# A change to a kernel

A Trainium2 kernel in raw Bass. Each change is traced through the code before it is run; then its result is given, and at the end why.

## The inputs

From the reference program:

~~~python
kernel_name = 'mk_xattn_ffn_d2_seqx_r8_a045a7'
~~~

The reference program's inputs, by name, type and shape:

~~~text
x: float32 [4, 256, 512]
ctx_4096: float32 [4, 1601, 512]
L0_xattn_Wq: float32 [512, 4096]
L0_xattn_Wk: float32 [512, 512]
L0_xattn_Wv: float32 [512, 512]
L0_xattn_Wo: float32 [4096, 512]
L0_ffn_gate_w: float32 [513, 3]
L0_ffn_gate_b: float32 [3]
L0_ffn_w1: float32 [3, 512, 512]
L0_ffn_b1: float32 [3, 512]
L0_ffn_w2: float32 [3, 512, 512]
L0_ffn_b2: float32 [3, 512]
L1_xattn_Wq_w: float32 [512, 512]
L1_xattn_Wq_b: float32 [512]
L1_xattn_Wk_w: float32 [512, 512]
L1_xattn_Wk_b: float32 [512]
L1_xattn_fn_w: float32 [512]
L1_xattn_qn_w: float32 [512]
L1_xattn_kn_w: float32 [512]
L1_ffn_gate_w: float32 [16, 512]
L1_ffn_w_gate_up: float32 [16, 256, 512]
L1_ffn_w_down: float32 [16, 512, 128]
L1_ffn_shared_w_gate_up: float32 [1024, 512]
L1_ffn_shared_w_down: float32 [512, 512]
~~~

## The kernel

This version passes the check below. Parts that the changes do not touch are left out, as marked.

~~~python
import math
from contextlib import ExitStack
import concourse.bass as bass
from concourse import mybir
F32 = mybir.dt.float32
F32R = mybir.dt.float32r
ALU = mybir.AluOpType
ACT = mybir.ActivationFunctionType
AX = mybir.AxisListType
P = 128
def new_semaphore(nc, held, name):
    held.append(nc.alloc_semaphore(name=name))
    return held[-1]
PRIMED = 1
def prime(nc, semaphores):
    for semaphore in semaphores:
        nc.gpsimd.sem_inc(semaphore, PRIMED)
def release(nc, held):
    nc.clear_and_free_semaphores(list(held))
    nc.all_engine_barrier()
    held.clear()
def tile_statistics(dve, stats, x_tile, tile, done):
    dve.bn_stats(stats[:, bass.ds(tile, 1), :].rearrange("p a s -> p (a s)"), x_tile).then_inc(done, 1)
def norm_block(nc, held, x_res, xn, stats, eps, name, load_from=None, constants=None, prefetch=None):
    tiles = x_res.shape[1]
    with ExitStack() as ctx:
        sb = lambda n, s, d=F32: ctx.enter_context(nc.sbuf_tensor(f"{name}_{n}", s, d))
        sem = lambda n: new_semaphore(nc, held, f"{name}_{n}")
        mean_var = sb("mean_var", [P, tiles, 2])
        var_eps = sb("var_eps", [P, tiles])
        deviation = sb("deviation", [P, tiles])
        inverse = sb("inverse", [P, tiles])
        shift = sb("shift", [P, tiles])
        x_loaded = [sem(f"x_loaded{t}") for t in range(tiles)] if load_from is not None else None
        zeroed, constants_ready = sem("zeroed"), sem("constants_ready")
        stats_done, mean_done, var_done = sem("stats_done"), sem("mean_done"), sem("var_done")
        deviation_done, inverse_done, shift_done, normed = (sem(n) for n in ("deviation_done", "inverse_done", "shift_done", "normed"))
        block = ctx.enter_context(nc.Block())
        if load_from is not None:
            rows = load_from.rearrange("b (t p) d -> (b t) p d", p=P)
            @block.sync
            def _(sp):
                for t in range(tiles):
                    sp.dma_start(x_res[:, t, :], rows[t]).then_inc(x_loaded[t], 16)
            @block.gpsimd
            def _(pool):
                ident, ones = constants
                pool.memset(ident[:, :], 0.0).then_inc(zeroed, 1)
                pool.memset(ones[:, :], 1.0).then_inc(constants_ready, 1)
                pool.wait_ge(zeroed, 1)
                pool.affine_select(out=ident[:, :], in_=ident[:, :], compare_op=ALU.not_equal, fill=1.0,
                                   base=0, pattern=[[-1, P]], channel_multiplier=1).then_inc(constants_ready, 1)
        if prefetch is not None:
            block.sync(prefetch)
        @block.vector
        def _(dve):
            if x_loaded:
                for t in range(tiles):
                    dve.wait_ge(x_loaded[t], 16)
                    dve.bn_stats(stats[:, t, :], x_res[:, t, :]).then_inc(stats_done, 1)
            for t in range(tiles):
                if x_loaded:
                    dve.wait_ge(stats_done, t + 1)
                dve.bn_aggr(mean_var[:, t, :], stats[:, t, :]).then_inc(mean_done, 1)
            dve.wait_ge(mean_done, tiles)
            dve.tensor_scalar(var_eps[:, :], mean_var[:, :, 1], eps, None, ALU.add).then_inc(var_done, 1)
            dve.wait_ge(deviation_done, 1)
            dve.reciprocal(inverse[:, :], deviation[:, :]).then_inc(inverse_done, 1)
            dve.wait_ge(inverse_done, 1)
            dve.scalar_tensor_tensor(shift[:, :], mean_var[:, :, 0], -1.0, inverse[:, :], ALU.mult, ALU.mult).then_inc(shift_done, 1)
            for t in range(0, tiles, 2):
                dve.tensor_scalar(xn[:, t, :], x_res[:, t, :], mean_var[:, t, 0:1], inverse[:, t:t + 1],
                                  ALU.subtract, ALU.mult).then_inc(normed, 1)
        @block.scalar
        def _(act):
            act.wait_ge(var_done, 1)
            act.activation(deviation[:, :], var_eps[:, :], ACT.Sqrt).then_inc(deviation_done, 1)
            act.wait_ge(shift_done, 1)
            for t in range(1, tiles, 2):
                act.activation(xn[:, t, :], x_res[:, t, :], ACT.Identity, scale=inverse[:, t:t + 1],
                               bias=shift[:, t:t + 1]).then_inc(normed, 1)
def split_projections(nc, held, x, ctx_in, wq, wk, wv, wo, x_res, xn, ident, ones, k_all, v_all, q_all, wo_all, first_loads):
    B, CTX, D = ctx_in.shape
    TILES = x_res.shape[1]
    TOK = TILES * P // B
    DC = D // P
    HD = P
    KVH = wk.shape[1] // HD
    HEADS = wq.shape[1] // HD
    WIDTH = k_all.shape[3] // 2
# ... lines 91 to 97 stand in the diff
    jobs_of = lambda q: KVH + tiles_of(q)
    FIRST_TILE = [sum(tiles_of(i) for i in range(q)) for q in range(len(CHUNKS) + 1)]
    FIRST_JOB = [sum(jobs_of(i) for i in range(q)) for q in range(len(CHUNKS) + 1)]
    CTX_TILES, KV_JOBS = FIRST_TILE[CTX_CHUNKS], FIRST_JOB[len(CHUNKS)]
    QC = len(CHUNKS) - CTX_CHUNKS
    JOBS = KV_JOBS + QC * HEADS
    rows_of = lambda q, t: min(P, CHUNKS[q][2] - P * t)
# ... lines 105 to 111 stand in the diff
        mean_var, var_eps = sb("mean_var", [P, TILES, 2]), sb("var_eps", [P, TILES])
        deviation, inverse = sb("deviation", [P, TILES]), sb("inverse", [P, TILES])
        x_stats = sb("x_stats", [P, TILES, 6])
        stage = sb("stage", [P, STAGES, D])
        hid_hi, hid_lo = sb("hid_hi", [P, 2, DC, N], F32R), sb("hid_lo", [P, 2, DC, N], F32R)
        w_hi, w_lo = sb("w_hi", [P, 2 * DC, N], F32R), sb("w_lo", [P, 2 * DC, N], F32R)
        w_raw = xn
        out = sb("out", [P, BANKS, 2 * N], F32R)
        raw = sb("raw", [P, RAW, N])
        split = sb("split", [P, WHL, 2, N], F32R)
        ps_t = ctx.enter_context(nc.psum_tensor("p_ps_t", [P, TP, N], F32))
        ps_j = ctx.enter_context(nc.psum_tensor("p_ps_j", [P, BANKS, N], F32))
        zeroed, constants_ready = sem("zeroed"), sem("constants_ready")
        x_loaded = [sem(f"x_loaded{t}") for t in range(TILES)]
        stats_done, mean_done, var_done = sem("stats_done"), sem("mean_done"), sem("var_done")
        deviation_done, inverse_done, latents_done = sem("deviation_done"), sem("inverse_done"), sem("latents_done")
        stage_loaded = [sem(f"stage_loaded{i}") for i in range(STAGES)]
        w_loaded = [sem(f"w_loaded{i}") for i in range(2 * DC)]
        w_hi_done, w_done = sem("w_hi_done"), sem("w_done")
        hid_ps, hid_hi_done, hid_done = sem("hid_ps"), sem("hid_hi_done"), sem("hid_done")
        job_ps, job_hi_done, job_done = sem("job_ps"), sem("job_hi_done"), sem("job_done")
        stored = [sem(f"stored{i}") for i in range(BANKS)]
        raw_loaded = [sem(f"raw_loaded{i}") for i in range(RAW)]
        split_hi_done, split_done = sem("split_hi_done"), sem("split_done")
        split_stored = [sem(f"split_stored{i}") for i in range(WHL)]
        block = ctx.enter_context(nc.Block())
        w_rows = [w.rearrange("(c p) n -> p c n", p=P) for w in (wk, wv)]
        wq_v = wq.rearrange("(c p) n -> p c n", p=P)
        x_rows = x.rearrange("b (t p) d -> (b t) p d", p=P)
        half_bank = lambda n: n % BANKS
        @block.sync
        def _(sp):
            def load_w(i):
                sp.dma_start(w_raw[:, i, :], w_rows[i // DC][:, i % DC, :]).then_inc(w_loaded[i], 16)
            def load_tile(q, t):
                tile = FIRST_TILE[q] + t
                b, c, _ = CHUNKS[q]
                if tile >= STAGES:
                    sp.wait_ge(hid_ps, tile - STAGES + 1)
                n = rows_of(q, t)
                sp.dma_start(stage[0:n, tile % STAGES, :], ctx_in[b, c + P * t:c + P * t + n, :]
                             ).then_inc(stage_loaded[tile % STAGES], 16)
            def load_weight(w):
                if w >= RAW:
                    sp.wait_ge(split_done, w - RAW + 1)
                if w < HEADS:
                    sp.dma_start(raw[:, w % RAW, :], wo[HD * w:HD * (w + 1), :]).then_inc(raw_loaded[w % RAW], 16)
                else:
                    h = w - HEADS
                    sp.dma_start(raw[:, w % RAW, :].rearrange("p (c n) -> p c n", c=DC), wq_v[:, :, HD * h:HD * (h + 1)]
                                 ).then_inc(raw_loaded[w % RAW], 16)
            def store_weight(w):
                sp.wait_ge(split_done, w + 1)
                sp.dma_start(wo_all[w], split[:, w % WHL, :, :].bitcast(F32).rearrange("p h n -> p (h n)")
                             ).then_inc(split_stored[w % WHL], 16)
            def store_job(n, dst, src):
                sp.wait_ge(job_done, n + 1)
                sp.dma_start(dst, src.bitcast(F32)).then_inc(stored[n % BANKS], 16)
            def store_keys(q, g):
                b, c, m = CHUNKS[q]
                n = FIRST_JOB[q] + g
                bank = out[:, n % BANKS, :]
                if c is None:
                    store_job(n, k_all[g, :, b:b + PER, :].rearrange("p b (h k) -> p (b h) k", h=2)[:, :, 0:TOK],
                              bank.rearrange("p (a k) -> p a k", a=2 * PER))
                else:
                    k0 = TOK + c
                    store_job(n, k_all[g, :, b, :].rearrange("p (h k) -> p h k", h=2)[:, :, k0:k0 + even(m)],
                              bank.rearrange("p (h k) -> p h k", h=2)[:, :, 0:even(m)])
            def store_values(q, t):
                b, c, _ = CHUNKS[q]
                n, rows = FIRST_JOB[q] + KVH + t, rows_of(q, t)
                if c is None:
                    b, k0 = b + t * P // TOK, t * P % TOK
                else:
                    k0 = TOK + c + P * t
                store_job(n, v_all[b, k0:k0 + rows].rearrange("r g d -> r (g d)"), out[0:rows, n % BANKS, :])
            def store_queries(h, m):
                n = KV_JOBS + QC * h + m
                store_job(n, q_all[h, :, PER * m:PER * (m + 1), :].rearrange("p b k -> p (b k)"), out[:, n % BANKS, :])
            load_tile(0, 0)
            for i in range(DC):
                load_w(i)
            for t in range(1, tiles_of(0)):
                load_tile(0, t)
            for i in range(DC, 2 * DC):
                load_w(i)
            for t in range(tiles_of(1)):
                load_tile(1, t)
            for w in range(RAW):
                load_weight(w)
            for t in range(TILES):
                sp.dma_start(x_res[:, t, :], x_rows[t]).then_inc(x_loaded[t], 16)
            for q in range(len(CHUNKS)):
                for j in range(jobs_of(q)):
                    n = FIRST_JOB[q] + j
                    if j < KVH:
                        store_keys(q, j)
                    else:
                        store_values(q, j - KVH)
                    if q + 2 < CTX_CHUNKS:
                        for t in range(tiles_of(q + 2)):
                            if j == min(spread(q) * t + 1, jobs_of(q) - 1):
                                load_tile(q + 2, t)
                    for w in range(HEADS):
                        if n == WO_JOB(w) + 2:
                            store_weight(w)
                            load_weight(w + RAW)
            for h in range(HEADS):
                if HEADS + h + RAW < 2 * HEADS:
                    load_weight(HEADS + h + RAW)
                for m in range(QC):
                    store_queries(h, m)
                if h == 3:
                    for i in range(BANKS):
# ... lines 227 to 233 stand in the diff
        def _(pool):
            pool.memset(ident[:, :], 0.0).then_inc(zeroed, 1)
            pool.memset(ones[:, :], 1.0).then_inc(constants_ready, 1)
            pool.wait_ge(zeroed, 1)
            pool.affine_select(out=ident[:, :], in_=ident[:, :], compare_op=ALU.not_equal, fill=1.0,
                               base=0, pattern=[[-1, P]], channel_multiplier=1).then_inc(constants_ready, 1)
            for w in range(2 * HEADS):
                pool.wait_ge(split_hi_done, w + 1)
                pool.tensor_tensor(split[:, w % WHL, 1, :], raw[:, w % RAW, :], split[:, w % WHL, 0, :].bitcast(F32),
                                   ALU.subtract).then_inc(split_done, 1)
        @block.tensor
        def _(pe):
            def twelve(o, s_hi, s_lo, m_hi, m_lo):
                for c in range(DC):
                    pe.matmul(o, s_hi(c), m_hi(c), start=c == 0, stop=False)
                    pe.matmul(o, s_hi(c), m_lo(c), start=False, stop=False)
                    mm = pe.matmul(o, s_lo(c), m_hi(c), start=False, stop=c == DC - 1)
                return mm
            def transpose_tile(q, t):
                tile, n = FIRST_TILE[q] + t, rows_of(q, t)
                if tile < CTX_TILES:
                    pe.wait_ge(stage_loaded[tile % STAGES], 16 * (tile // STAGES + 1))
                else:
                    pe.wait_ge(latents_done, tile - CTX_TILES + 1)
                if tile >= TP:
                    pe.wait_ge(hid_done, tile - TP + 1)
                for c in range(DC):
                    tr = pe.transpose(ps_t[:, tile % TP, c * P:c * P + n], stage[0:n, tile % STAGES, c * P:(c + 1) * P], ident[0:n, 0:n])
                tr.then_inc(hid_ps, 1)
            def bank_free(n):
                if n >= BANKS:
                    pe.wait_ge(job_done, n - BANKS + 1)
            def keys(q, g):
                n, a, m = FIRST_JOB[q] + g, q % 2, even(CHUNKS[q][2])
                if g == 0:
                    pe.wait_ge(hid_done, FIRST_TILE[q + 1])
                    if q == 0:
                        pe.wait_ge(w_done, DC)
                bank_free(n)
                twelve(ps_j[:, n % BANKS, 0:m], lambda c: w_hi[:, c, HD * g:HD * (g + 1)], lambda c: w_lo[:, c, HD * g:HD * (g + 1)],
                       lambda c: hid_hi[:, a, c, 0:m], lambda c: hid_lo[:, a, c, 0:m]).then_inc(job_ps, 1)
            def values(q, t):
                n, a, rows, c0 = FIRST_JOB[q] + KVH + t, q % 2, even(rows_of(q, t)), P * t
                if q == 0 and t == 0:
                    pe.wait_ge(w_done, 2 * DC)
                bank_free(n)
                twelve(ps_j[0:rows, n % BANKS, :], lambda c: hid_hi[:, a, c, c0:c0 + rows], lambda c: hid_lo[:, a, c, c0:c0 + rows],
                       lambda c: w_hi[:, DC + c, :], lambda c: w_lo[:, DC + c, :]).then_inc(job_ps, 1)
            def queries(h, m):
                n, s = KV_JOBS + QC * h + m, (HEADS + h) % WHL
                if m == 0:
                    pe.wait_ge(split_done, HEADS + h + 1)
                bank_free(n)
                twelve(ps_j[:, n % BANKS, :], lambda c: split[:, s, 0, HD * c:HD * (c + 1)], lambda c: split[:, s, 1, HD * c:HD * (c + 1)],
                       lambda c: hid_hi[:, m, c, :], lambda c: hid_lo[:, m, c, :]).then_inc(job_ps, 1)
            pe.wait_ge(constants_ready, 2)
            for t in range(tiles_of(0)):
                transpose_tile(0, t)
            for q in range(len(CHUNKS)):
                for j in range(jobs_of(q)):
                    if q + 1 < len(CHUNKS):
                        for t in range(tiles_of(q + 1)):
                            if j == spread(q) * t:
                                transpose_tile(q + 1, t)
                    if j < KVH:
                        keys(q, j)
                    else:
                        values(q, j - KVH)
            for h in range(HEADS):
                for m in range(QC):
                    queries(h, m)
        def job_views(n, part):
            bank, ps = out[:, n % BANKS, :], ps_j[:, n % BANKS, :]
            if n >= KV_JOBS:
                q, j = CTX_CHUNKS, 0
            else:
                q = max(i for i in range(len(CHUNKS)) if FIRST_JOB[i] <= n)
                j = n - FIRST_JOB[q]
            if j >= KVH:
                rows = even(rows_of(q, j - KVH))
                return (bank.rearrange("p (g h d) -> p g h d", g=KVH, h=2)[0:rows, :, part, :],
                        ps.rearrange("p (g d) -> p g d", g=KVH)[0:rows])
            if CHUNKS[q][1] is None:
                return (bank.rearrange("p (b h k) -> p b h k", b=PER, h=2)[:, :, part, :],
                        ps.rearrange("p (b k) -> p b k", b=PER))
            m = even(CHUNKS[q][2])
            return bank[:, N * part:N * part + m], ps[:, 0:m]
        @block.scalar
        def _(act):
            def tile_high(q, t):
                tile, n = FIRST_TILE[q] + t, rows_of(q, t)
                act.wait_ge(hid_ps, tile + 1)
                if q >= 2:
                    act.wait_ge(job_ps, FIRST_JOB[q - 1])
                act.activation(hid_hi[:, q % 2, :, P * t:P * t + n],
                               ps_t[:, tile % TP, :].rearrange("p (c n) -> p c n", c=DC)[:, :, 0:n], ACT.Copy).then_inc(hid_hi_done, 1)
            def job_high(n):
                act.wait_ge(job_ps, n + 1)
                if n >= BANKS:
                    act.wait_ge(stored[n % BANKS], 16 * (n // BANKS))
                hi, ps = job_views(n, 0)
                act.activation(hi, ps, ACT.Copy).then_inc(job_hi_done, 1)
            def weight_high(w):
                act.wait_ge(raw_loaded[w % RAW], 16 * (w // RAW + 1))
                if w >= HEADS + WHL:
                    act.wait_ge(job_ps, KV_JOBS + QC * (w - WHL - HEADS + 1))
                elif w >= WHL:
                    act.wait_ge(split_stored[w % WHL], 16 * (w // WHL))
                act.activation(split[:, w % WHL, 0, :], raw[:, w % RAW, :], ACT.Copy).then_inc(split_hi_done, 1)
            def w_high(i):
                act.wait_ge(w_loaded[i], 16)
                act.activation(w_hi[:, i, :], w_raw[:, i, :], ACT.Copy).then_inc(w_hi_done, 1)
            tile_high(0, 0)
            for i in range(DC):
                w_high(i)
            for t in range(1, tiles_of(0)):
                tile_high(0, t)
            for i in range(DC, 2 * DC):
                w_high(i)
            for q in range(len(CHUNKS)):
                for j in range(jobs_of(q)):
                    n = FIRST_JOB[q] + j
                    if q + 1 < len(CHUNKS):
                        for t in range(tiles_of(q + 1)):
# ... lines 358 to 364 stand in the diff
                        if n == WO_JOB(w):
                            weight_high(w)
                    if n >= KV_JOBS - 2:
                        weight_high(HEADS + n - (KV_JOBS - 2))
            for h in range(HEADS):
                job_high(KV_JOBS + QC * h)
                if h + 2 < HEADS:
                    weight_high(HEADS + h + 2)
                job_high(KV_JOBS + QC * h + 1)
        @block.vector
        def _(dve):
            def moments(t):
                dve.wait_ge(x_loaded[t], 16)
                dve.bn_stats(x_stats[:, t, :], x_res[:, t, :]).then_inc(stats_done, 1)
                dve.wait_ge(stats_done, t + 1)
                dve.bn_aggr(mean_var[:, t, :], x_stats[:, t, :]).then_inc(mean_done, 1)
            def variances():
                dve.wait_ge(mean_done, TILES)
                dve.tensor_scalar(var_eps[:, :], mean_var[:, :, 1], 1e-5, None, ALU.add).then_inc(var_done, 1)
            def inverses():
                dve.wait_ge(deviation_done, 1)
                dve.reciprocal(inverse[:, :], deviation[:, :]).then_inc(inverse_done, 1)
                dve.wait_ge(inverse_done, 1)
            def latents(i):
                tile = CTX_TILES + i
                dve.wait_ge(hid_ps, tile - STAGES + 1)
                dve.tensor_scalar(stage[:, tile % STAGES, :], x_res[:, i, :], mean_var[:, i, 0:1], inverse[:, i:i + 1],
                                  ALU.subtract, ALU.mult).then_inc(latents_done, 1)
            def tile_low(q, t):
                tile, n = FIRST_TILE[q] + t, rows_of(q, t)
                dve.wait_ge(hid_hi_done, tile + 1)
                dve.tensor_tensor(hid_lo[:, q % 2, :, P * t:P * t + n],
                                  ps_t[:, tile % TP, :].rearrange("p (c n) -> p c n", c=DC)[:, :, 0:n],
                                  hid_hi[:, q % 2, :, P * t:P * t + n].bitcast(F32), ALU.subtract).then_inc(hid_done, 1)
            def job_low(n):
                dve.wait_ge(job_hi_done, n + 1)
                hi, ps = job_views(n, 0)
                dve.tensor_tensor(job_views(n, 1)[0], ps, hi.bitcast(F32), ALU.subtract).then_inc(job_done, 1)
            def w_low(i):
                dve.wait_ge(w_hi_done, i + 1)
                dve.tensor_tensor(w_lo[:, i, :], w_raw[:, i, :], w_hi[:, i, :].bitcast(F32), ALU.subtract).then_inc(w_done, 1)
            tile_low(0, 0)
            for i in range(DC):
                w_low(i)
            for t in range(1, tiles_of(0)):
                tile_low(0, t)
            for i in range(DC, 2 * DC):
                w_low(i)
            for q in range(len(CHUNKS)):
                for j in range(jobs_of(q)):
                    n = FIRST_JOB[q] + j
                    if q + 1 < len(CHUNKS):
                        for t in range(tiles_of(q + 1)):
                            if j == spread(q) * t:
                                if q + 1 >= CTX_CHUNKS:
# ... lines 420 to 430 stand in the diff
def grouped_attention_block(nc, held, x, ctx_in, wq, wk, wv, wo, x_res, xn, stats, ident, ones):
    B, CTX, D = ctx_in.shape
    TOK = x_res.shape[1] * P // B
    QT = TOK // P
    HD = P
    KVH = wk.shape[1] // HD
    HPG = wq.shape[1] // HD // KVH
    HEADS = KVH * HPG
    UNITS = B * HEADS
    KEYS = TOK + CTX
    WIDTH = KEYS + KEYS % 2
    BANK = 512
    CHUNKS = [(c, min(BANK, WIDTH - c)) for c in range(0, WIDTH, BANK)]
    HALVES = [(0, 2 * BANK), (2 * BANK, KEYS)]
    SCALE = 1.0 / math.sqrt(HD)
    SQ = 32
    RUNS = P // SQ
    RUN = 480
    BLOCKS = RUN // SQ
    RUN_KEYS = [min(RUN, KEYS - RUN * c) for c in range(RUNS)]
    block_rows = lambda k: max(SQ * c + min(SQ, n - SQ * k) for c, n in enumerate(RUN_KEYS) if n > SQ * k)
    PAIRS = -(-BLOCKS // 2)
    pair_blocks = lambda p: min(2, BLOCKS - 2 * p)
    RING = 4
    KPIECES, VPIECES = 4, RUNS + 1
    PIECE = 2 * WIDTH // KPIECES
    assert QT == 2 and len(CHUNKS) == 4 and HPG == 8 and RUN_KEYS == [480, 480, 480, 417] and PAIRS == 8
    assert [block_rows(k) for k in range(BLOCKS)] == [P] * 13 + [97, 96] and WIDTH % 2 == 0
    with ExitStack() as ctx:
        sb = lambda n, s, d=F32: ctx.enter_context(nc.sbuf_tensor(f"a_{n}", s, d))
        sem = lambda n: new_semaphore(nc, held, f"a_{n}")
        dram = lambda n, s: nc.dram_tensor(f"a_{n}", s, F32).ap()
        k_all, v_all = dram("k_all", [KVH, P, B, 2 * WIDTH]), dram("v_all", [B, KEYS, KVH, 2 * HD])
        q_all, wo_all = dram("q_all", [HEADS, P, B, 2 * TOK]), dram("wo_all", [HEADS, P, 2 * D])
        k_buf, v_buf = [sb("k_buf0", [P, 2 * WIDTH], F32R)], [sb("v_buf0", [P, BLOCKS, 2 * HD], F32R)]
        q_buf, wo_buf = sb("q_buf", [P, 2, 2, TOK], F32R), sb("wo_buf", [P, 2, 2, D], F32R)
        k_loaded, v_loaded = [sem(f"k_loaded{a}") for a in range(2)], [sem(f"v_loaded{a}") for a in range(2)]
        q_loaded, wo_loaded = [sem(f"q_loaded{a}") for a in range(2)], [sem(f"wo_loaded{a}") for a in range(2)]
        def batch_of(t, b):
            return t[:, bass.ds(b, 1)].rearrange("p o n -> p (o n)")
        def load_keys(sp, b, g, a, i):
            sp.dma_start(k_buf[a][:, PIECE * i:PIECE * (i + 1)].bitcast(F32), batch_of(k_all[g], b)[:, PIECE * i:PIECE * (i + 1)]
                         ).then_inc(k_loaded[a], 16)
        def load_values(sp, b, g, a, c):
            keys_of = v_all[bass.ds(b, 1)].rearrange("o k g d -> (o k) g d")
            if c < RUNS:
                whole = RUN_KEYS[c] // SQ
                sp.dma_start(v_buf[a][SQ * c:SQ * (c + 1), 0:whole, :].bitcast(F32),
                             keys_of[RUN * c:RUN * c + SQ * whole, g, :].rearrange("(k i) d -> i k d", i=SQ)
                             ).then_inc(v_loaded[a], 16)
            else:
                whole = RUN_KEYS[-1] // SQ
                rest = RUN_KEYS[-1] % SQ
                sp.dma_start(v_buf[a][P - SQ:P - SQ + rest, whole, :].bitcast(F32), keys_of[KEYS - rest:KEYS, g, :]
                             ).then_inc(v_loaded[a], 16)
        def load_queries(sp, b, h):
            sp.dma_start(q_buf[:, h % 2, :, :].bitcast(F32).rearrange("p h n -> p (h n)"), batch_of(q_all[h], b)
                         ).then_inc(q_loaded[h % 2], 16)
# ... lines 489 to 502 stand in the diff
        probs = [sb(f"probs{j}", [P, KEYS]) for j in range(QT)]
        traded_odd = sb("traded", [P, RUNS, QT, RUN])
        traded_even = xn[:, :, :].rearrange("p t d -> p (t d)")[:, 0:QT * RUNS * RUN].rearrange("p (g j r) -> p g j r", j=QT, g=RUNS)
        traded = [traded_even, traded_odd[:, :, :, :]]
        turned = sb("turned", [P, RING, 2, TOK])
        pt_hi, pt_lo = sb("pt_hi", [P, RING, 2, TOK], F32R), sb("pt_lo", [P, RING, 2, TOK], F32R)
        inv_wide, o_scaled = sb("inv_wide", [P, TOK]), sb("o_scaled", [P, TOK])
        o_hi, o_lo = sb("o_hi", [P, TOK], F32R), sb("o_lo", [P, TOK], F32R)
        half_max, neg_max = sb("half_max", [P, 2]), sb("neg_max", [P, QT])
        half_sum, row_sum, row_inv = sb("half_sum", [P, 2, QT, 2]), sb("row_sum", [P, QT]), sb("row_inv", [P, QT])
        ps_s = ctx.enter_context(nc.psum_tensor("a_ps_s", [P, 4, BANK], F32))
        ps_y = ctx.enter_context(nc.psum_tensor("a_ps_y", [P, QT, BANK], F32))
        ps_o = ctx.enter_context(nc.psum_tensor("a_ps_o", [P, BANK], F32))
        ps_i = ctx.enter_context(nc.psum_tensor("a_ps_i", [P, BANK], F32))
        s_flat = ps_s[:, :, :].rearrange("p c n -> p (c n)")
        edge_zeroed = sem("edge_zeroed")
        s_ps, max_done, neg_max_done, probs_done = sem("s_ps"), sem("max_done"), sem("neg_max_done"), sem("probs_done")
        sum_done, inv_done, inv_ps, wide_done = sem("sum_done"), sem("inv_done"), sem("inv_ps"), sem("wide_done")
        trade_done = [[sem(f"trade_done{j}{half}") for half in range(2)] for j in range(QT)]
        turn_done, pt_hi_done, pt_done, pv_ps = sem("turn_done"), sem("pt_hi_done"), sem("pt_done"), sem("pv_ps")
        scale_done, o_hi_done, o_done = sem("scale_done"), sem("o_hi_done"), sem("o_done")
        y_ps, y_added, stats_done = sem("y_ps"), sem("y_added"), sem("stats_done")
        TRADE = 32
        block = ctx.enter_context(nc.Block())
        def wait(engine, done, count):
            if not isinstance(count, int) or count > 0:
                engine.wait_ge(done, count)
        class Unit:
            def __init__(self, b, r):
                self.b, self.r, self.n = b, r, b * HEADS + r
                self.live = not isinstance(b, int) or 0 <= self.n < UNITS
                self.head, self.batch = r % HEADS, b + r // HEADS
                self.first_of_group, self.first_of_batch = self.head % HPG == 0, self.head == 0
                self.a = r % 2
                self.use = b * (HEADS // 2) + r // 2
                self.group_a, self.group_use = (r // HPG) % 2, b * (KVH // 2) + r // (2 * HPG)
        def run(engine, step, steps):
            for r in range(HEADS):
                step(0, r)
            with engine.Fori(1, B) as b:
                for r in range(HEADS):
                    step(b, r)
            for r in range(steps):
                step(B, r)
        @block.sync
        def _(sp):
            def trade(u, j, half):
                if not u.live:
                    return
                wait(sp, probs_done, 4 * u.n + 2 * j + half + 1)
                if j == 0 and half == 0:
                    wait(sp, turn_done, PAIRS * (u.n - 1))
                for c in (2 * half, 2 * half + 1):
                    n = RUN_KEYS[c]
                    sp.dma_start(traded[u.a][SQ * c:SQ * (c + 1), :, j, 0:n], probs[j][:, RUN * c:RUN * c + n]
                                 ).then_inc(trade_done[j][half], 16)
            def queries(u):
                if u.live and u.n >= 2:
                    sp.wait_ge(s_ps, 4 * (u.n - 1))
                    load_queries(sp, u.batch, u.head)
            def output_weights(u):
                if u.live and u.n >= 2:
                    sp.wait_ge(y_ps, u.n - 1)
                    load_output_weights(sp, u.head)
            def piece(u):
                if not u.live or isinstance(u.n, int) and u.n < HPG:
                    return
                i = u.head % HPG
                if i < KPIECES:
                    if i == 0:
                        wait(sp, s_ps, 4 * (u.n - HPG))
                    load_keys(sp, u.batch, u.head // HPG, u.group_a, i)
                else:
                    if i == KPIECES:
                        wait(sp, pv_ps, PAIRS * (u.n - KPIECES - HPG))
                    load_values(sp, u.batch, u.head // HPG, u.group_a, i - KPIECES)
                    if i == HPG - 1:
                        load_values(sp, u.batch, u.head // HPG, u.group_a, i - KPIECES + 1)
            def step(b, r):
                v = Unit(b, r - 8)
# ... lines 583 to 612 left out
        def _(pe):
# ... lines 614 to 617 left out
            def scores(u, j, half):
                if not u.live:
                    return
                if j == 0 and half == 0:
                    pe.wait_ge(q_loaded[u.a], 16 * (u.use + 1))
                    if u.first_of_group:
                        pe.wait_ge(k_loaded[u.group_a], 16 * KPIECES * (u.group_use + 1))
                wait(pe, probs_done, 4 * u.n + 2 * j + half - 1)
                k = k_buf[u.group_a]
                for c in (2 * half, 2 * half + 1):
                    c0, n = CHUNKS[c]
# ... lines 629 to 631 left out
            def weigh_values(u, lo, hi):
# ... lines 633 to 635 left out
                for p in range(lo, hi):
                    pe.wait_ge(pt_done, PAIRS * u.n + p + 1)
                    if p == 0:
                        wait(pe, scale_done, u.n)
                        if u.first_of_group:
                            pe.wait_ge(v_loaded[u.group_a], 16 * VPIECES * (u.group_use + 1))
# ... lines 642 to 822 left out
def softmax_rows(dve, chain, scores, logits, row, row2, exp_wait, max_done):
    E = logits.shape[2]
# ... lines 825 to 841 left out
def gated_experts_block(nc, held, gate_w, gate_b, w1, b1, w2, b2, x_res, xn, stats, ident, ones, batches):
    TILES, D = x_res.shape[1], x_res.shape[2]
    E, _, F = w1.shape
    DC, FC = D // P, F // P
# ... lines 846 to 848 left out
    BANK = 512
# ... lines 850 to 854 left out
    assert E == len(FUNCTIONS) and TPB == 2 and VISION <= P and PIECES == STEPS and D == BANK and F == BANK
    with ExitStack() as ctx:
# ... lines 857 to 878 left out
        part, share = rest, hit
# ... lines 880 to 1038 left out
        def _(dve):
# ... lines 1040 to 1079 left out
            def shares():
                dve.wait_ge(choices_ps, 1)
                for b in range(batches):
                    tiles = slice(TPB * b, TPB * (b + 1))
                    pick = lambda i: choices[:, b, i, :].unsqueeze(1).to_broadcast([P, TPB, E])
                    chain.link(dve.tensor_tensor(part[:, tiles, :], pick(0), wide(best[:, tiles], E), ALU.mult))
                    chain.link(dve.tensor_tensor(share[:, tiles, :], pick(1), wide(runner[:, tiles], E), ALU.mult))
                    chain.link(dve.tensor_tensor(share[:, tiles, :], share[:, tiles, :], part[:, tiles, :], ALU.add))
# ... lines 1088 to 1115 left out
def normed_attention_block(nc, held, ctx_in, wq, bq, wk, bk, fn_w, qn_w, kn_w, x_res, xn, stats, ident, ones):
    B, CTX, D = ctx_in.shape
    TILES = x_res.shape[1]
    QT = TILES // B
    TOK = QT * P
    DC = D // P
    KT = -(-CTX // P)
    LAST = CTX - (KT - 1) * P
    WIDTH = CTX + CTX % 2
    BANK = 512
    CHUNKS = [(c, min(BANK, WIDTH - c)) for c in range(0, WIDTH, BANK)]
    HALVES = [(0, 2 * BANK), (2 * BANK, CTX)]
# ... lines 1128 to 1138 left out
    assert len(CHUNKS) == 4 and D == BANK and QT == 2 and GROUPS == 4 and LAST < P and KT % 2 == 1 and STEPS % 2 == 0
    with ExitStack() as ctx:
# ... lines 1141 to 1165 left out
        queries = xn[:, :, :].rearrange("p t d -> p (t d)").rearrange("p (b n) -> p b n", b=B)
# ... lines 1167 to 1200 left out
        def _(sp):
# ... lines 1202 to 1207 left out
            with sp.Fori(0, B) as b:
# ... lines 1209 to 1214 left out
                for t in range(RING):
                    load_tile((b + 1) % B, t)
        @block.gpsimd
        def _(pool):
# ... lines 1219 to 1222 left out
            with pool.Fori(0, B) as b:
# ... lines 1224 to 1234 left out
        def _(pe):
# ... lines 1236 to 1275 left out
            for i in range(B):
                if i + 1 < B:
# ... lines 1278 to 1285 left out
            sum_query_squares(B - 1)
# ... lines 1287 to 1289 left out
            pe.wait_ge(q_kept, DC * B)
            pe.wait_ge(q_root, 1)
            with pe.Fori(0, B) as b:
# ... lines 1293 to 1312 left out
                for s in range(STEPS):
# ... lines 1314 to 1316 left out
                    for f in range(DC):
                        if s:
                            pe.wait_ge(k_done, DC * (STEPS * b + s - 1) + f + 1)
                        elif f == 0:
# ... lines 1321 to 1326 left out
                def scores(j):
                    for half in range(2):
                        if j:
                            pe.wait_ge(s_scaled, PRIMED + 2 * QT * b + half + 1)
                        for ch in (2 * half, 2 * half + 1):
                            c0, n = CHUNKS[ch]
# ... lines 1333 to 1378 left out
        def _(act):
            def weights_hi(n):
                act.wait_ge(w_ps, n + 1)
                if n == DC:
                    act.wait_ge(qp_ps, DC * B)
# ... lines 1384 to 1397 left out
            for i in range(B):
                if i + 1 < B:
# ... lines 1400 to 1406 left out
            act.wait_ge(qs_ps, B)
# ... lines 1408 to 1423 left out
            with act.Fori(0, B) as b:
# ... lines 1425 to 1490 left out
        def _(dve):
# ... lines 1492 to 1512 left out
            for i in range(B):
                if i + 1 < B:
# ... lines 1515 to 1535 left out
            with dve.Fori(0, B) as b:
# ... lines 1537 to 1620 left out
def routed_experts_block(nc, held, gate_w, w_gate_up, w_down, shared_gate_up, shared_down, x_res, xn, ident, ones, out):
    TILES, D = x_res.shape[1], x_res.shape[2]
    E, I2, _ = w_gate_up.shape
    I = I2 // 2
    SHARED = shared_down.shape[1] // I
    N = E + SHARED
    DC = D // P
    BANK = 512
# ... lines 1629 to 1631 left out
    assert TILES == 8 and I == P and D == BANK and TC == 2 and E % 2 == 0 and SHARED % 2 == 0
    with ExitStack() as ctx:
# ... lines 1634 to 1649 left out
        share = sb("share", [P, TILES, N])
# ... lines 1651 to 1666 left out
        def _(sp):
# ... lines 1668 to 1686 left out
            for t in range(TILES):
                sp.wait_ge(added, TILES * (N - 1) + t + 1)
# ... lines 1689 to 1691 left out
        def _(pool):
            pool.iota(ramp[:, :], pattern=[[-1, E]], base=E, channel_multiplier=0,
                      allow_small_or_imprecise_dtypes=True).then_inc(pads_set, 1)
            pool.memset(share[:, :, E:N], 1.0).then_inc(pads_set, 1)
        @block.tensor
        def _(pe):
# ... lines 1698 to 1723 left out
            def down(n, last, a, t):
# ... lines 1725 to 1731 left out
                elif last is not None:
# ... lines 1733 to 1735 left out
            def expert(last, n, a, pair, following=True):
                for slot in range(TC * 4):
# ... lines 1738 to 1740 left out
                    elif last is not None:
# ... lines 1742 to 1769 left out
            with pe.Fori(0, N // 2 - 1) as i:
                expert(2 * i, 2 * i + 1, 1, i + 1)
                expert(2 * i + 1, 2 * i + 2, 0, i + 1)
            expert(N - 2, N - 1, 1, None, following=False)
            for t in range(2, TILES):
                down(N - 1, None, 1, t)
        @block.scalar
        def _(act):
# ... lines 1778 to 1784 left out
            def hidden(n, last, tc):
# ... lines 1786 to 1788 left out
                elif last is not None:
# ... lines 1790 to 1794 left out
                elif last is not None:
# ... lines 1796 to 1820 left out
            with act.Fori(0, N // 2 - 1) as i:
                expert(2 * i, 2 * i + 1, 1)
                expert(2 * i + 1, 2 * i + 2, 0)
            expert(N - 2, N - 1, 1, following=False)
            hidden(N - 1, None, 1)
        @block.vector
        def _(dve):
# ... lines 1828 to 1842 left out
            def add(n, last, t):
# ... lines 1844 to 1846 left out
                elif last is not None:
# ... lines 1848 to 1898 left out
            with dve.Fori(0, N // 2 - 1) as i:
                expert(2 * i, 2 * i + 1, 1)
                expert(2 * i + 1, 2 * i + 2, 0)
            expert(N - 2, N - 1, 1, following=False)
            product(N - 1, 1)
            add(N - 1, None, 2)
            product_lo(N - 1, 1)
            for t in range(3, TILES):
                add(N - 1, None, t)
def layers(nc, x, ctx_4096, L0_xattn_Wq, L0_xattn_Wk, L0_xattn_Wv, L0_xattn_Wo, L0_ffn_gate_w, L0_ffn_gate_b, L0_ffn_w1,
# ... lines 1909 to 1911 left out
    B, S, D = x.shape
    held = []
    with ExitStack() as ctx:
        sb = lambda n, s: ctx.enter_context(nc.sbuf_tensor(n, s, F32))
        x_res, xn = sb("x_res", [P, B * S // P, D]), sb("xn", [P, B * S // P, D])
        stats = sb("stats", [P, B * S // P, 6])
# ... lines 1918 to 1921 left out
        gated_experts_block(nc, held, L0_ffn_gate_w, L0_ffn_gate_b, L0_ffn_w1, L0_ffn_b1, L0_ffn_w2, L0_ffn_b2, x_res, xn, stats, ident,
                            ones, B)
# ... lines 1924 to 1947 left out
~~~

## The check

Each version is built for the chip and then run in the instruction-level simulator with its race detector on. The run must end, and the outputs must be finite and agree with the reference within bounds. A version can fail by a data race, a semaphore race, a deadlock, NaN or inf, wrong values, a read of memory that it has not written, or a refusal by the build. The simulator fills memory that was never written with NaN and refuses most reads of bytes that still belong to an earlier tile.

## Change 1, to the kernel above

~~~diff
--- before.py
+++ after.py
@@ -91,7 +91,8 @@
     N = 512
     STAGES, TP, BANKS, RAW, WHL = 4, 2, 4, 3, 3
     PER = N // TOK
-    CHUNKS = [(b, c, min(N, CTX - c)) for b in range(B) for c in range(0, CTX, N)]
+    STEP = CTX // (4 * P) * P
+    CHUNKS = [(b, STEP * c, STEP if c < 3 else CTX - 3 * STEP) for b in range(B) for c in range(4)]
     CTX_CHUNKS = len(CHUNKS)
     CHUNKS += [(PER * m, None, N) for m in range(B // PER)]
     tiles_of = lambda q: -(-CHUNKS[q][2] // P)
@@ -105,7 +106,7 @@
     even = lambda n: n + n % 2
     spread = lambda q: jobs_of(q) // 4
     WO_JOB = lambda w: 8 + 3 * w
-    assert CTX_TILES % STAGES == 0 and DC * N == 4 * P * DC and QC == 2 and CTX_CHUNKS % 2 == 0 and KV_JOBS % BANKS == 0
+    assert CTX_TILES % STAGES == 0 and CTX - 3 * STEP <= N and DC * N == 4 * P * DC and QC == 2 and CTX_CHUNKS % 2 == 0 and KV_JOBS % BANKS == 0
     with ExitStack() as ctx:
         sb = lambda n, s, d=F32: ctx.enter_context(nc.sbuf_tensor(f"p_{n}", s, d))
         sem = lambda n: new_semaphore(nc, held, f"p_{n}")
@@ -227,7 +228,8 @@
                         sp.wait_ge(stored[i], 16 * (KV_JOBS // BANKS + 1))
                     for i in range(WHL):
                         sp.wait_ge(split_stored[i], 16 * len(range(i, HEADS, WHL)))
-                    first_loads(sp)
+                if h >= 3:
+                    first_loads(sp, h - 3)
             for i in range(BANKS):
                 sp.wait_ge(stored[i], 16 * (JOBS // BANKS))
         @block.gpsimd
@@ -358,7 +360,7 @@
                             if j == spread(q) * t:
                                 tile_high(q + 1, t)
                     job_high(n)
-                    if n == FIRST_JOB[3]:
+                    if n == FIRST_JOB[5]:
                         act.wait_ge(var_done, 1)
                         act.activation(deviation[:, :], var_eps[:, :], ACT.Sqrt).then_inc(deviation_done, 1)
                     for w in range(HEADS):
@@ -420,11 +422,11 @@
                                     latents(FIRST_TILE[q + 1] + t - CTX_TILES)
                                 tile_low(q + 1, t)
                     job_low(n)
-                    if q == 1:
+                    if q == 3:
                         moments(j)
-                    if n == FIRST_JOB[2]:
+                    if n == FIRST_JOB[4]:
                         variances()
-                    if n == FIRST_JOB[4]:
+                    if n == FIRST_JOB[6]:
                         inverses()
             for n in range(KV_JOBS, JOBS):
                 job_low(n)
@@ -489,14 +491,14 @@
         def load_output_weights(sp, h):
             sp.dma_start(wo_buf[:, h % 2, :, :].bitcast(F32).rearrange("p h n -> p (h n)"), wo_all[h]
                          ).then_inc(wo_loaded[h % 2], 16)
-        def first_loads(sp):
-            for i in range(KPIECES):
+        def first_loads(sp, i):
+            if i < KPIECES:
                 load_keys(sp, 0, 0, 0, i)
-            for c in range(VPIECES):
-                load_values(sp, 0, 0, 0, c)
-            for h in range(2):
-                load_queries(sp, 0, h)
-                load_output_weights(sp, h)
+            elif i < KPIECES + VPIECES:
+                load_values(sp, 0, 0, 0, i - KPIECES)
+            elif i < KPIECES + VPIECES + 2:
+                load_queries(sp, 0, i - KPIECES - VPIECES)
+                load_output_weights(sp, i - KPIECES - VPIECES)
         split_projections(nc, held, x, ctx_in, wq, wk, wv, wo, x_res, xn, ident, ones, k_all, v_all, q_all, wo_all, first_loads)
         k_buf.append(sb("k_buf1", [P, 2 * WIDTH], F32R))
         v_buf.append(sb("v_buf1", [P, BLOCKS, 2 * HD], F32R))
~~~

### Trace

**1. The diff, hunk by hunk.**
- Hunk 1: `CHUNKS` changes from cuts of 512 to `STEP`-sized cuts. It feeds every tile and job index, the widths in `hid_hi`, `hid_lo`, `ps_j` and `out`, and the DRAM slices of `k_all` and `v_all`.
- Hunk 2: the assert gains `CTX - 3 * STEP <= N`.
- Hunk 3: `first_loads(sp)` at `h == 3` becomes `first_loads(sp, h - 3)` for each `h >= 3`.
- Hunk 4: the Sqrt on the scalar engine moves from `FIRST_JOB[3]` to `FIRST_JOB[5]`.
- Hunk 5: `moments` moves from q 1 to q 3, `variances` to `FIRST_JOB[4]`, `inverses` to `FIRST_JOB[6]`.
- Hunk 6: `first_loads` issues one piece per call, with `k_loaded`, `v_loaded`, `q_loaded`, `wo_loaded`.

**2. Numbers.** `RUN_KEYS == [480, 480, 480, 417]` sums to KEYS = 1857. QT = 2 gives TOK = 256, so CTX = 1601 and WIDTH = 1858. TILES = 8 gives B = 4. D = 512, DC = 4, KVH = 4, HEADS = 32.
Old widths per batch were 512, 512, 512, 65, with tiles 4, 4, 4, 1 and jobs 8, 8, 8, 5. STEP = 1601 // 512 * 128 = 384. New widths are 384, 384, 384, 449, with tiles 3, 3, 3, 4 and jobs 7, 7, 7, 8. Both give CTX_TILES = 52 and KV_JOBS = 4·29 + 16 = 132. JOBS = 196. 449 <= 512, and the asserts on 52, 16 and 132 hold.

**3. Does the stage ring still turn without a cycle?** The prologue loads tiles 0 to 5. Tile 4 waits `hid_ps` 1 and tile 5 waits 2, which need only tiles 0 and 1, issued before. In the middle, q = 2 has spread 7 // 4 = 1. `transpose_tile(3, t)` runs at j = 0, 1, 2, 3, and `load_tile(4, t)` for t = 0..2 comes at j = 1, 2, 3. Its slot's last tile is chunk 3's tile t, transposed at j = t, which is earlier. For q = 1, `load_tile(3, 3)` at j = 4 needs chunk 2's tile 2, transposed at j = 2. For q = 3, spread is 2, and three tiles fall at j = 0, 2, 4. At q = 15 the latents fall at j = 0, 2, 4, 6 of 8. Every tile is reached, and PE, scalar and vector all place tile work before job n, so no cycle appears.

**4. Is a hid slot overwritten while in use?** `tile_high(q, t)` has `act.wait_ge(job_ps, FIRST_JOB[q - 1])`, which means that all jobs of chunk q − 2 have finished. For q = 3 this is 14, the end of chunk 1. `tile_low` follows `hid_hi_done`. The slot is free before both writes.

**5. Statistics.** `moments(j)` must run for 8 values. Chunk 3 has 8 jobs (21 to 28), so `mean_done` reaches 8. `variances` runs after job 29. The scalar engine waits `var_done` after job 36, and `inverses` waits `deviation_done` after job 43. Each is behind its producer. The first `latents` comes at chunk 15, long after `dve.wait_ge(inverse_done, 1)`.

**6. `first_loads`.** h = 3..13 gives i = 0..10: four key pieces, five value pieces, two query and weight pairs. Later i fall through. The totals are `k_loaded` 64, `v_loaded` 80, and 16 on each of the query and weight semaphores, as before. The waits at `h == 3` precede every call: `stored[i]` at 16·34 covers jobs to 135, which are heads 0 and 1. Can a later store's increments fill that count? `job_high(n)` waits `stored` at `16 * (n // BANKS)`, so store n is issued only after store n − 4 landed. The reads of `q_all`, `k_all`, `v_all` and `wo_all` are ordered.

**7. DRAM ranges.** Last chunk: c = 1152, k0 = 1408, `even(449)` = 450, end 1858 = WIDTH. Values, t = 3: k0 = 1792, 65 rows, end 1857 = KEYS. These fit and do not overlap.

**8. Who writes the padded column?** The last chunk is odd in width, and `keys` uses `m = even(CHUNKS[q][2])` = 450 with `lambda c: hid_hi[:, a, c, 0:m]`. So columns 0 to 449 are read. The writer is `hid_hi[:, q % 2, :, P * t:P * t + n]`, and for t = 3, n = min(128, 449 − 384) = 65, which covers 384 to 448. Column 449 is not written by chunk 3.

Does an earlier chunk leave finite data there? Chunk 3 uses slot 1. The only earlier user of slot 1 is chunk 1, width 384, which wrote columns 0 to 383. Before the change chunk 1 was 512 wide and chunk 3 read up to column 65, so old finite data filled the extra column. Now the wide latent chunk 17, the only one that fills slot 1 to 511, comes long after.

**9. Does a memset cover it?** The gpsimd body writes only `ident`, `ones` and `split[..., 1, :]`. The scalar and vector writers of `hid_hi` and `hid_lo` are `tile_high` and `tile_low` alone. `hid_hi` and `hid_lo` are fresh SBUF tensors, distinct from `xn`. No printed line fills column 449 of slot 1.

**10. The failing read.** `keys(3, 0)`, job 21, streams `hid_hi[:, 1, c, 0:450]` and then `hid_lo` of the same range. `values(3, 3)` does it again: rows = even(65) = 66, stationary columns 384:450. The pad's results would largely be dropped: only 65 value rows are stored, and key 1857 lies outside KEYS. The operand read itself still takes never-written bytes, which hold NaN in the simulator, and `out` receives the NaN through `job_high`.

**11. Weighing.** The ring, statistics and split first loads close. The read of column 449 is certain on every schedule, and it comes first, at job 21. Its cause is memory never written; a NaN seen in PSUM afterwards is the same fault one instruction later. The forecast is a refused read of unwritten memory, with a NaN report as the nearest alternative.

Verdict before the run: it reads memory that it has not written, or goes out of bounds (chance of passing: 5 in 100).

### Result

The version read memory that it had not written, or went out of bounds.

~~~text
RuntimeError: Attempt to read data for sbuf tensor p_hid_hi (id: 21) accessed memory that's partially uninitialized
~~~

## Trying a fix

Step 10 found this fault: `p_hid_hi` in the message is `hid_hi`, whose slot 1 column 449 is read by `keys(3, 0)` through `even(449)` = 450 but never written. `tile_high` and, for `hid_lo`, `tile_low` stop at n = 65; both must write the even width. The new `CHUNKS` removed the old filler.

~~~diff
--- before.py
+++ after.py
@@ -324,5 +324,5 @@
         def _(act):
             def tile_high(q, t):
-                tile, n = FIRST_TILE[q] + t, rows_of(q, t)
+                tile, n = FIRST_TILE[q] + t, even(rows_of(q, t))
                 act.wait_ge(hid_ps, tile + 1)
                 if q >= 2:
@@ -394,5 +394,5 @@
                                   ALU.subtract, ALU.mult).then_inc(latents_done, 1)
             def tile_low(q, t):
-                tile, n = FIRST_TILE[q] + t, rows_of(q, t)
+                tile, n = FIRST_TILE[q] + t, even(rows_of(q, t))
                 dve.wait_ge(hid_hi_done, tile + 1)
                 dve.tensor_tensor(hid_lo[:, q % 2, :, P * t:P * t + n],
~~~

Both splits now write columns 384 to 449 before `hid_done` releases the products. The added PSUM source is column 65 of each `ps_t` section: tile 12 shares its slot with full tile 10, so finite data lies there, and tiles 25, 38 and 51 follow full tiles too. No count or space total changes. The remaining risk is a refusal of that leftover PSUM column, or a second fault behind the first. Chance of passing: 88 in 100.

The patched version passed the check.

The pass confirms that the even width in `tile_high` and `tile_low` closes the read and that the simulator accepts the leftover `ps_t` column; the patched version was not run on a chip. The patch cures the fault, adds no wait and gives up no part of the change. The pad holds old finite data, as in the original. "both must write the even width" is too strong: a zero fill of that column, ordered before the first product, would also do.

## Why change 1 failed

The deciding rule, that the simulator refuses a matmul's read of unwritten bytes, comes from the check and the message. In the original kernel chunk 3 read columns 0 to 65 of a slot that chunk 1 had filled to 511, so the rounded width always met finite data.

On a chip (not run) likely only the checker objects. The pad feeds only key column 1857 and value row 65 of its tile. `store_values` stores 65 rows, and `HALVES` ends at KEYS = 1857, though the softmax lines are left out. The original already fed old data there.

The trace in hindsight. The forecast before the first run was right. Step 8 decided it: it set the read end against the last written column and against chunk 1's width of 384. Step 9 then ruled out another writer among the printed lines. Recounted, 52 tiles, 132 and 196 jobs, job 21, `FIRST_JOB` values 14, 29, 36 and 43, the 11 working calls of `first_loads` and the DRAM ends 1858 and 1857 all stand. The patched version keeps the chunk cuts, the moved statistics and the split `first_loads`, so its pass settles for the simulator that these neither deadlock nor race. Step 10's NaN reaching `out` was not run, since the read was refused first.

To carry over. When loop cuts are moved and a consumer rounds an odd width up, compare the rounded read end with the columns that earlier users of that same buffer slot wrote; a padding column may have been initialised only by a wider earlier chunk.
